# A change to a kernel

A Trainium2 kernel in Tile. Each change is traced through the code before it is run; then its result is given, and at the end why.

## The inputs

The reference program's inputs, by name, type and shape:

~~~text
x: float32 [16, 256, 256]
ctx_1024: float32 [16, 256, 256]
mask_BxSxS2_if1: int32 [16, 256, 256]
L0_attn_in_w: float32 [1024, 256]
L0_attn_conv_w: float32 [512, 1, 4]
L0_attn_conv_b: float32 [512]
L0_attn_xproj_w: float32 [48, 512]
L0_attn_dt_w: float32 [512, 16]
L0_attn_dt_b: float32 [512]
L0_attn_A_log: float32 [512, 16]
L0_attn_D: float32 [512]
L0_attn_out_w: float32 [256, 512]
L0_xattn_Wq: float32 [256, 256]
L0_xattn_bq: float32 [256]
L0_xattn_Wk: float32 [256, 256]
L0_xattn_bk: float32 [256]
L0_xattn_Wv: float32 [256, 256]
L0_xattn_bv: float32 [256]
L0_xattn_Wo: float32 [256, 256]
L0_xattn_bo: float32 [256]
L0_ffn_gate_w: float32 [7, 256]
L0_ffn_expert_bias: float32 [7]
L0_ffn_sw1: float32 [256, 256]
L0_ffn_sb1: float32 [256]
L0_ffn_sw2: float32 [256, 256]
L0_ffn_sb2: float32 [256]
L0_ffn_rw1: float32 [7, 256, 256]
L0_ffn_rb1: float32 [7, 256]
L0_ffn_rw2: float32 [7, 256, 256]
L0_ffn_rb2: float32 [7, 256]
L1_attn_wq: float32 [256, 1024]
L1_attn_wk_down: float32 [256, 64]
L1_attn_wv_down: float32 [256, 64]
L1_attn_wk_up: float32 [32, 128]
L1_attn_wv_up: float32 [32, 128]
L1_attn_wo: float32 [1024, 256]
L1_xattn_Wq: float32 [256, 256]
L1_xattn_bq: float32 [256]
L1_xattn_Wk: float32 [256, 256]
L1_xattn_bk: float32 [256]
L1_xattn_Wv: float32 [256, 256]
L1_xattn_bv: float32 [256]
L1_xattn_Wp: float32 [256, 256]
L1_xattn_bp: float32 [256]
L1_ffn_Wg: float32 [256, 8]
L1_ffn_W1: float32 [8, 256, 512]
L1_ffn_W2: float32 [8, 512, 256]
~~~

## The kernel

This version passes the check below. Parts that the changes do not touch are left out, as marked.

~~~python
from contextlib import ExitStack, nullcontext
import numpy as np
import concourse.bass as bass
import concourse.tile as tile
from concourse import mybir
from concourse.masks import make_causal_mask, make_identity
from concourse._compat import with_exitstack
F32 = mybir.dt.float32
F32R = mybir.dt.float32r
BF16 = mybir.dt.bfloat16
I32 = mybir.dt.int32
U32 = mybir.dt.uint32
AF = mybir.ActivationFunctionType
ALU = mybir.AluOpType
AX = mybir.AxisListType
P = 128
NB, S, D = 16, 256, 256
NI = S // P
KD = D // P
EPS = 1e-5
NEG = -1.0e9
FAR = -1.0e30
# ... lines 23 to 29 stand in the diff
E0, HID0 = 8, 256
H1, NKV, HD1, LAT = 8, 2, 128, 32
E1, HID1 = 8, 512
TB = 2 * S
GB = 8
GT = GB * S
GTT = GT // P
STAGE = 512
ROUND = 1.5 * 2.0**23
class Model:
    def __init__(self, ctx, tc, a):
        self.tc, self.nc, self.a = tc, tc.nc, a
        nc = self.nc
        self.const = ctx.enter_context(tc.tile_pool(name="const", bufs=1))
        self.small = ctx.enter_context(tc.tile_pool(name="small", bufs=3))
        self.dram = ctx.enter_context(
            tc.tile_pool(name="scratch", bufs=2, space=bass.MemoryType.DRAM)
        )
        self.ident = self.const.tile([P, P], F32, name="ident")
        make_identity(nc, self.ident)
# ... lines 50 to 57 left out
        self.steps = self.const.tile([P, GTT], F32, name="steps")
        for t, step, across in ((self.iota, 1, 0), (self.token, P, 1), (self.steps, P, 0)):
# ... lines 60 to 77 left out
        nc.vector.tensor_sub(self.ahead, self.iota, column.to_broadcast([P, P]))
        self.before = self.const.tile([P, P], BF16, name="before")
        nc.vector.tensor_scalar(self.before, self.ahead, 0.0, None, ALU.is_gt)
        self.ident_bf = self.const.tile([P, P], BF16, name="ident_bf")
        nc.vector.tensor_copy(self.ident_bf, self.ident)
        self.far = [self.const.tile([P, P], BF16, name=f"far{n}") for n in range(2)]
        for t, op in zip(self.far, (ALU.is_gt, ALU.is_lt)):
            nc.vector.tensor_scalar(t, self.ahead, 0.0, FAR, op, ALU.mult)
        self.x = [self.const.tile([P, NI, D], F32, name=f"x{b}") for b in range(NB)]
    def open_psum(self, ctx):
        for name, bufs in (("mm", 3), ("s", 3), ("acc", 2)):
            pool = self.tc.tile_pool(name=f"ps_{name}", bufs=bufs, space=bass.MemoryType.PSUM)
            setattr(self, f"ps_{name}", ctx.enter_context(pool))
# ... lines 91 to 95 left out
    def split(self, pool, src, tag):
        hi = pool.tile(list(src.shape), F32R, tag=f"{tag}_hi", name=f"{tag}_hi")
        lo = pool.tile(list(src.shape), F32R, tag=f"{tag}_lo", name=f"{tag}_lo")
        self.nc.scalar.copy(hi, src)
        self.nc.vector.tensor_sub(lo, src, hi.bitcast(F32))
        return hi, lo
    def load_split(self, pool, stage, name):
# ... lines 103 to 109 left out
        for n in range(0, flat[0].shape[1], STAGE):
            here = slice(n, min(n + STAGE, flat[0].shape[1]))
            t = stage.tile([P, STAGE], F32, tag="stage", name="stage")
# ... lines 113 to 116 left out
    def load_split_rows(self, pool, stage, name):
        ap = self.a[name]
        flat = ap.rearrange("e n -> (e n)").unsqueeze(0)
# ... lines 120 to 125 left out
            x = stage.tile([1, step], F32, tag="stage", name="row_in")
# ... lines 127 to 132 left out
    def at(parts, *index):
        return tuple(t[(slice(None), *index)] for t in parts)
# ... lines 135 to 144 left out
    def mm(self, shape):
        return self.ps_mm.tile(shape, F32, tag="mm", name="mm")
# ... lines 147 to 150 left out
    def matmul(self, out, pairs):
        last = len(pairs) - 1
        for n, (lhsT, rhs) in enumerate(pairs):
            self.nc.tensor.matmul(out, lhsT, rhs, start=(n == 0), stop=(n == last))
    def transposed(self, pool, src, tag):
        ps = self.mm([P, KD, NI, P])
        for k in range(KD):
            for i in range(NI):
                self.nc.tensor.transpose(ps[:, k, i, :], src[:, i, k * P : (k + 1) * P], self.ident)
        t = pool.tile([P, KD, S], F32, tag=tag, name=tag)
        self.nc.scalar.copy(t.rearrange("p k t -> p (k t)"), ps.rearrange("p k i t -> p (k i t)"))
        return t
    def layernorm(self, xb):
# ... lines 164 to 172 left out
        for i in range(NI):
            nc.vector.tensor_scalar(
                xb[:, i, :], xb[:, i, :], mv[:, i, 0:1], rstd[:, i : i + 1], ALU.subtract, ALU.mult
            )
    def project_out(self, xb, lhsT, rhs, n, bias=None):
        nc = self.nc
        ps = self.mm([P, NI, D])
# ... lines 180 to 182 left out
        if bias is not None:
            nc.vector.tensor_add(xb, xb, bias.unsqueeze(1).to_broadcast([P, NI, D]))
        self.layernorm(xb)
def tokens(i):
    return slice(i * P, (i + 1) * P)
def interleave(*parts):
    todo = list(parts)
    while todo:
        for p in list(todo):
            if next(p, todo) is todo:
                todo.remove(p)
def weave(*parts):
    todo = [[0, n, p] for p, n in parts]
    while todo:
        now = min(todo, key=lambda t: (t[0] + 0.5) / t[1])
        now[0] += 1
# ... lines 199 to 204 stand in the diff
class Mamba:
    def __init__(self, m, ctx):
        self.m, self.tc, self.nc = m, m.tc, m.nc
        tc, nc, a = m.tc, m.nc, m.a
        w = ctx.enter_context(tc.tile_pool(name="l0a_w", bufs=1))
# ... lines 210 to 217 stand in the diff
        self.ps_mm = ctx.enter_context(tc.tile_pool(name="l0a_mm", bufs=2, space=psum))
        self.in_w, self.cols, self.xproj, self.out_w = [
            m.load(w, f"l0a_{n}") for n in ("in", "cols", "xproj", "out")
        ]
        cols = self.cols
        self.conv_w, self.conv_b, self.skip = cols[:, :, :NTAP], cols[:, :, NTAP], cols[:, :, NTAP + 1]
        self.A = w.tile([P, DC, NST], F32, name="A")
        nc.scalar.activation(self.A, cols[:, :, NTAP + 2 :], AF.Exp)
        nc.vector.tensor_scalar_mul(self.A, self.A, -1.0)
        self.dt_w = w.tile([KS, DI], F32R, name="l0a_dt")
        with tc.tile_pool(name="l0a_stage", bufs=1) as stage:
            dt = stage.tile([KS, DI], F32, name="l0a_dt_in")
            lo = stage.tile([KS, DI], F32R, name="l0a_dt_lo")
            nc.gpsimd.memset(dt, 0.0)
            for at in range(3):
                nc.sync.dma_start(dt[at * TT : at * TT + RANK], a["l0a_dt"])
            for at in range(2):
                nc.sync.dma_start(dt[RANK + at : RANK + at + 1], a["l0a_dtb"])
            nc.scalar.copy(self.dt_w, dt)
            nc.vector.tensor_sub(lo, dt, self.dt_w.bitcast(F32))
            raw, lo = self.dt_w.bitcast(F32), lo.bitcast(F32)
            nc.sync.dma_start(raw[2 * TT : 2 * TT + RANK], lo[2 * TT : 2 * TT + RANK])
            nc.sync.dma_start(raw[RANK + 1 : RANK + 2], lo[RANK + 1 : RANK + 2])
        self.one_at = w.tile([P, 1], F32, name="l0a_one_at")
        both = w.tile([P, 2], F32, name="l0a_both")
        for at in range(2):
            nc.vector.tensor_scalar(
                both[:, at : at + 1], m.ahead[:, 0:1], float(-(RANK + at)), None, ALU.is_equal
            )
        nc.vector.tensor_add(self.one_at, both[:, 0:1], both[:, 1:2])
# ... lines 248 to 264 stand in the diff
                f = (2 * pair + j) * P
# ... lines 266 to 272 stand in the diff
                c = 2 * pair + j
                nc.scalar.activation(
                    u[:, c], ps[:, j], AF.Identity,
                    bias=self.conv_b[:, c : c + 1], scale=self.conv_w[:, c, NTAP - 1 : NTAP],
                )
                for back in range(1, NTAP):
                    nc.vector.scalar_tensor_tensor(
                        u[:, c, back:], ps[:, j, : S - back],
                        self.conv_w[:, c, NTAP - 1 - back : NTAP - back], u[:, c, back:],
# ... lines 282 to 305 stand in the diff
        for c in range(0, DC, 2):
            two = slice(c, c + 2)
            ps = self.mm([P, 2, S])
            for j in range(2):
                f = (c + j) * P
                nc.tensor.matmul(ps[:, j], self.dt_w[:, f : f + P], dt, start=True, stop=True)
            e = self.one.tile([P, 2, S], F32, tag="e", name="e")
            w = self.one.tile([P, 2, S], F32, tag="w", name="w")
            with tc.issue_after(loaded.ins):
                nc.scalar.activation(e, ps, AF.Abs)
            nc.vector.tensor_scalar_max(delta[:, two], ps, 0.0)
            nc.scalar.activation(e, e, AF.Exp, scale=-1.0)
            nc.vector.tensor_scalar_add(w, e, 1.0)
            nc.vector.scalar_tensor_tensor(e, w, 1.0, e, ALU.subtract, ALU.subtract)
            nc.scalar.activation(w, w, AF.Ln)
            nc.gpsimd.tensor_add(delta[:, two], delta[:, two], w)
            nc.gpsimd.tensor_sub(delta[:, two], delta[:, two], e)
            nc.gpsimd.tensor_mul(du[:, two], delta[:, two], u[:, two])
# ... lines 324 to 329 stand in the diff
                nc.tensor.transpose(ps[:, c], du[:, c, tokens(i)], m.ident)
            parts = self.one.tile([P, 2, width], F32R, tag="by_step", name="by_step")
            flat = ps.rearrange("p c d -> p (c d)")
            nc.scalar.copy(parts[:, 0, :DI], flat)
            nc.vector.tensor_sub(parts[:, 1, :DI], flat, parts[:, 0, :DI].bitcast(F32))
            ps = self.mm([P, 2 * NST])
# ... lines 336 to 352 stand in the diff
        for half in range(2):
            t = self.two.tile([KS, NT, TT, HN], F32R, tag="diag", name="diag")
            for i in range(0, NT, NT // 2):
                nc.gpsimd.tensor_tensor(
                    t[:, i : i + NT // 2],
                    self.diagonal.unsqueeze(1).unsqueeze(3).to_broadcast(shape),
                    B[:, i : i + NT // 2, half * HN : (half + 1) * HN]
                    .unsqueeze(2).to_broadcast(shape),
                    ALU.mult,
# ... lines 362 to 409 stand in the diff
        ps = self.mm([P, NI, D])
        for i in range(NI):
            m.matmul(ps[:, i], [(out[:, c, tokens(i)], self.out_w[:, c]) for c in range(DC)])
            yield
        nc.vector.tensor_add(xb, xb, ps)
        m.layernorm(xb)
# ... lines 416 to 422 stand in the diff
    w = ctx.enter_context(tc.tile_pool(name="l0xm_w", bufs=1))
    wq, wk, wv, wo, cols = [m.load(w, f"l0xm_{n}") for n in ("q", "k", "v", "o", "cols")]
    n_rows = H * 32 + D
    rows = w.tile([P, n_rows], F32, name="rows")
    nc.sync.dma_start(rows, a["l0xm_rows"].unsqueeze(0).to_broadcast([P, n_rows]))
    b_v, b_o = rows[:, : H * 32], rows[:, H * 32 :]
    two = ctx.enter_context(tc.tile_pool(name="l0xm_2", bufs=2))
    three = ctx.enter_context(tc.tile_pool(name="l0xm_3", bufs=3))
    groups = H * 32 // P
    tc.keep_in_program_order(m.load_exp_and_ln())
    for b in range(NB):
        ctxT = two.tile([P, KD, S], F32, tag="ctxT", name="ctxT")
        nc.sync.dma_start(ctxT, a["ctxT"][b].rearrange("(k p) t -> p k t", p=P))
        mask = two.tile([P, NI, S], I32, tag="mask", name="mask")
        nc.sync.dma_start(mask, a["mask"][b].rearrange("(i p) k -> p i k", p=P))
        xT = m.transposed(two, m.x[b], "xT")
        qT = two.tile([P, groups, S], F32, tag="qT", name="qT")
        kT = two.tile([P, groups, S], F32, tag="kT", name="kT")
        for pair in range(groups // 2):
            ps_q, ps_k = m.mm([P, 2, S]), m.mm([P, 2, S])
            for j in range(2):
                g = 2 * pair + j
                f = slice(g * P, (g + 1) * P)
                m.matmul(ps_q[:, j, :], [(wq[:, k, f], xT[:, k, :]) for k in range(KD)])
                nc.vector.tensor_scalar(
                    qT[:, g, :], ps_q[:, j, :], cols[:, g : g + 1], DK**-0.5, ALU.add, ALU.mult
# ... lines 449 to 455 left out
        for i in range(NI):
            ps = m.mm([P, H * 32])
            m.matmul(ps, [(ctxT[:, k, tokens(i)], wv[:, k, :]) for k in range(KD)])
            nc.vector.tensor_add(v[:, i, :], ps, b_v)
        oT = two.tile([P, groups, S], F32, tag="oT", name="oT")
        for g in range(groups):
            out = m.acc([P, S])
            for j in range(4):
                r = slice(j * 32, j * 32 + DK)
                ps = m.score([P, NI, S])
                for i in range(NI):
                    m.matmul(ps[:, i, :], [(qT[r, g, tokens(i)], kT[r, g, :])])
                s = three.tile([P, NI, S], F32, tag="s", name="s_sb")
# ... lines 469 to 473 left out
                for i in range(NI):
                    e = two.tile([P, S], F32, tag="e", name="e")
                    nc.scalar.activation(
                        e, s[:, i, :], AF.Exp, bias=top[:, i : i + 1],
# ... lines 478 to 480 left out
                for i in range(NI):
                    nc.vector.tensor_scalar(
                        s[:, i, :], s[:, i, :], top[:, i : i + 1], total[:, i : i + 1],
                        ALU.add, ALU.subtract,
                    )
                ps = m.mm([P, NI, S])
                for kc in range(NI):
                    for i in range(NI):
                        nc.tensor.transpose(ps[:, kc, tokens(i)], s[:, i, tokens(kc)], m.ident)
                pT = three.tile([P, NI, S], F32, tag="pT", name="pT")
                if j % 2:
                    nc.vector.tensor_copy(pT, ps)
                else:
                    nc.scalar.copy(pT, ps)
                f = slice(g * P + j * 32, g * P + (j + 1) * 32)
# ... lines 496 to 500 left out
        m.project_out(
            m.x[b], lambda g, i: oT[:, g, tokens(i)], lambda g: wo[:, g, :], groups, bias=b_o
        )
class LogAttention:
    def __init__(self, m, ctx):
        self.m, self.tc, self.nc = m, m.tc, m.nc
        tc, nc, a = m.tc, m.nc, m.a
        w = ctx.enter_context(tc.tile_pool(name="l0x_w", bufs=1))
        self.one = ctx.enter_context(tc.tile_pool(name="l0x_1", bufs=1))
        self.two = ctx.enter_context(tc.tile_pool(name="l0x_2", bufs=2))
        self.three = ctx.enter_context(tc.tile_pool(name="l0x_3", bufs=3))
        self.four = ctx.enter_context(tc.tile_pool(name="l0x_4", bufs=4))
        self.ready, self.sums, self.banks = {}, {}, 0
        with tc.tile_pool(name="l0x_in", bufs=2) as stage:
# ... lines 515 to 518 left out
        nc.sync.dma_start(self.b_kv, a["l0x_bkv"].unsqueeze(0).to_broadcast([P, 2 * D]))
        self.b_o = w.tile([P, D], F32, name="l0x_bo")
        nc.sync.dma_start(self.b_o, a["l0x_bo"].unsqueeze(0).to_broadcast([P, D]))
# ... lines 522 to 524 left out
        nc.vector.tensor_scalar(head, m.ahead[:, 0:1], -1.0 / DK, -0.5 + 0.5 / DK, ALU.mult, ALU.add)
        nc.vector.tensor_scalar(head, head, ROUND, ROUND, ALU.add, ALU.subtract)
        row = w.tile([P, P], F32, name="l0x_row")
        nc.vector.tensor_scalar(row, m.iota, 1.0 / DK, -0.5 + 0.5 / DK, ALU.mult, ALU.add)
        nc.vector.tensor_scalar(row, row, ROUND, ROUND, ALU.add, ALU.subtract)
        self.same = w.tile([P, P], F32, name="l0x_same")
        nc.vector.tensor_tensor(self.same, row, head.to_broadcast([P, P]), ALU.is_equal)
        self.mine = w.tile([P, KD, 4, 32], F32, name="l0x_mine")
        for k in range(KD):
            nc.vector.tensor_scalar_add(row[:, 0:1], head, float(k * P // DK))
            nc.vector.tensor_tensor(
                self.mine[:, k], m.iota[:, :32].unsqueeze(1).to_broadcast([P, 4, 32]),
                row[:, 0:1].unsqueeze(2).to_broadcast([P, 4, 32]), ALU.is_equal,
# ... lines 538 to 545 left out
    def project(self, b):
# ... lines 547 to 549 left out
        c = self.one.tile([P, KD, S], F32, tag="l0x_c", name="l0x_c")
# ... lines 551 to 555 left out
        parts = [
            pool.tile([P, 2, KD, S], F32R, tag=f"l0x_{n}parts", name=f"l0x_{n}parts")
            for pool, n in ((self.four, "q"), (self.one, "k"))
        ]
        d = m.dram.tile([2, 2, D, S], F32, tag="l0x_qk", name="l0x_qk")
        def send(n):
# ... lines 562 to 565 left out
            for s in range(2):
                for at, part in enumerate((0, 0, 1) if n else (0, 1, 0)):
                    r = slice(s * SLOT + at * DK, s * SLOT + (at + 1) * DK)
# ... lines 569 to 572 left out
        xT = m.transposed(self.two, m.x[b], "l0x_xT")
        yield
        ps = m.mm([P, KD, S])
        for f in range(KD):
            r = slice(f * P, (f + 1) * P)
            nc.tensor.matmul(ps[:, f], self.b_qk[:, 0, r], self.ones, start=True, stop=False)
            for k in range(KD):
                nc.tensor.matmul(
                    ps[:, f], self.wq[:, k, r], xT[:, k], start=False, stop=k == KD - 1
                )
        nc.scalar.mul(parts[0][:, 0], ps, DK**-0.5)
        nc.vector.scalar_tensor_tensor(
            parts[0][:, 1], ps, DK**-0.5, parts[0][:, 0].bitcast(F32), ALU.mult, ALU.subtract
        )
        yield
        send(0)
        ps = m.mm([P, KD, S])
        for f in range(KD):
            r = slice(f * P, (f + 1) * P)
# ... lines 592 to 595 left out
        nc.scalar.copy(parts[1][:, 0], ps)
        nc.vector.tensor_sub(parts[1][:, 1], ps, parts[1][:, 0].bitcast(F32))
        yield
        send(1)
        kv = self.two.tile([P, NI, 2 * D], F32, tag="l0x_tkv", name="l0x_tkv")
        for i in range(NI):
            ps = m.mm([P, 2 * D])
            m.matmul3(
                ps, [(m.at(cT, k, tokens(i)), m.at(self.wkv, k)) for k in range(KD)]
            )
            nc.vector.tensor_add(kv[:, i], ps, self.b_kv)
            yield
        ps = m.mm([P, KD, P + 2])
# ... lines 609 to 620 left out
        nc.vector.tensor_mul(vk, ps[:, :, :P], self.same.unsqueeze(1).to_broadcast([P, KD, P]))
        vsum = self.two.tile([P, KD, P], F32, tag="l0x_vsum", name="l0x_vsum")
        nc.vector.tensor_mul(
            vsum, self.mine.rearrange("p k r h -> p k (r h)"),
            ps[:, :, P : P + 1].to_broadcast([P, KD, P]),
        )
        yield
        ps = m.mm([P, KD, D])
        for k in range(KD):
            nc.tensor.matmul(ps[:, k], vk[:, k], self.wo[:, k], start=True, stop=True)
        g = m.split(self.three, ps, "l0x_g")
        yield
        ps = m.mm([P, D])
        m.matmul(ps, [(vsum[:, k], self.wo[:, k]) for k in range(KD)])
        vo = self.three.tile([P, D], F32R, tag="l0x_vo", name="l0x_vo")
        nc.scalar.copy(vo, ps)
        nc.vector.tensor_sub(vo[64:96], ps[64:96], vo[64:96].bitcast(F32))
        self.ready[b] = parts[0], g, vo
    def attend(self, b):
# ... lines 640 to 643 left out
        for s in range(2):
            for h0 in range(0, HH, 2):
                for i in range(NI):
                    ps = self.bank([P, 2, S])
                    for h in range(h0, h0 + 2):
                        nc.tensor.matmul(
                            ps[:, h - h0], q4[:, s, h, tokens(i)], k4[:, h],
# ... lines 651 to 656 left out
                    for h in range(2):
                        e = self.two.tile([P, S], F32, tag="l0x_e", name="e")
                        nc.scalar.activation(
                            e, ps[:, h], AF.Exp, bias=top[:, i, at + h : at + h + 1],
                            accum_out=total[:, i, at + h : at + h + 1],
                        )
                    yield
        nc.scalar.activation(total, total, AF.Ln)
        nc.vector.tensor_sub(top, top, total)
        three = self.two.tile([P, NI, 4, 32], F32, tag="l0x_three", name="l0x_three")
        hi = m.small.tile([P, NI, H], F32R, tag="l0x_hi", name="l0x_hi")
        nc.gpsimd.memset(three, 0.0)
        nc.vector.tensor_copy(hi, top)
        for at in (0, 2):
            nc.vector.tensor_copy(three[:, :, at, :H], hi.bitcast(F32))
        nc.vector.tensor_sub(three[:, :, 1, :H], top, hi.bitcast(F32))
        ps = m.mm([P, S])
        for i in range(NI):
            nc.tensor.transpose(
                ps[:, tokens(i)], three[:, i].rearrange("p r h -> p (r h)"), m.ident
# ... lines 677 to 680 left out
    def finish(self, b):
        m, nc = self.m, self.nc
        yield
        (parts, g, vo), lT = self.ready.pop(b), self.sums.pop(b)
        ps = m.mm([P, NI, D])
        for i in range(NI):
            m.matmul3(
                ps[:, i],
                [
                    ((parts[:, 0, k, tokens(i)], parts[:, 1, k, tokens(i)]), m.at(g, k))
                    for k in range(KD)
                ],
                stop=False,
            )
            nc.tensor.matmul(ps[:, i], lT[:96, tokens(i)], vo[:96], start=False, stop=True)
        xb = m.x[b]
        yield
        nc.vector.tensor_add(xb, xb, ps)
        nc.gpsimd.tensor_add(xb, xb, self.b_o.unsqueeze(1).to_broadcast([P, NI, D]))
        m.layernorm(xb)
def find_masked(m):
    nc = m.nc
    count = m.const.tile([1, 1], I32, name="masked")
    with m.tc.tile_pool(name="masked", bufs=2) as pool, \
            m.tc.tile_pool(name="masked_1", bufs=1) as one:
        found = one.tile([P, NI, S], F32, name="found")
# ... lines 707 to 711 left out
        row = one.tile([P, 1], F32, name="found_row")
        nc.vector.tensor_reduce(row, found, AX.XY, ALU.max)
        ps = m.mm([1, 2])
# ... lines 715 to 717 left out
def cross_attention(m, ctx):
    la = LogAttention(m, ctx)
    m.tc.keep_in_program_order(m.load_exp_and_ln())
    for n in range(NB + 3):
        parts = (la.finish, 3, 2), (la.attend, 2, 16), (la.project, 0, 8)
# ... lines 723 to 734 left out
class Dispatch:
    def __init__(self, m, place, n_experts):
# ... lines 737 to 741 left out
        iota8 = m.iota[:, :8].unsqueeze(2).to_broadcast([P, 8, GTT])
        for j in range(2):
            nc.vector.tensor_tensor(
                chosen[:, j], place[:, j, :].unsqueeze(1).to_broadcast([P, 8, GTT]), iota8,
# ... lines 746 to 749 left out
        ps = m.score([P, 2, 8, GTT])
# ... lines 751 to 753 left out
        nc.vector.tensor_tensor_scan(
            upto.rearrange("p e t -> p (e t)"), m.keep.rearrange("p e t -> p (e t)"),
            ps[:, 1].rearrange("p e t -> p (e t)"), 0.0, ALU.mult, ALU.add,
# ... lines 757 to 760 left out
        nc.vector.tensor_tensor(
            more, upto[:, :, GTT - 1 :].to_broadcast([P, 8, GTT]),
            m.steps.unsqueeze(1).to_broadcast([P, 8, GTT]), ALU.is_gt,
        )
        nc.vector.tensor_reduce(n_tiles, more, AX.X, ALU.add)
        nc.vector.tensor_tensor_scan(ends, m.ones8, n_tiles, 0.0, ALU.mult, ALU.add)
# ... lines 767 to 769 left out
        nc.vector.tensor_tensor(
            past, m.iota[0:1, :n_owner].unsqueeze(2).to_broadcast(shape),
            ends[0:1, : n_experts - 1].unsqueeze(1).to_broadcast(shape), ALU.is_ge,
        )
        owner = pool.tile([1, n_owner], F32, tag="owner", name="owner")
        nc.vector.tensor_reduce(owner, past, AX.X, ALU.add)
# ... lines 776 to 783 left out
        nc.vector.tensor_add(rank, rank, base.unsqueeze(2).to_broadcast([P, 8, GTT]))
        nc.vector.tensor_mul(chosen, chosen, rank.unsqueeze(1).to_broadcast(wide))
        slot = pool.tile([P, 2, GTT], F32, tag="slot", name="slot")
        nc.vector.tensor_reduce(slot, chosen.rearrange("p j e t -> p j t e"), AX.X, ALU.add)
        self.slot = m.routed.tile([P, 2, GTT], I32, tag="slot_i", name="slot_i")
# ... lines 789 to 791 left out
        nc.vector.tensor_scalar(col, slot, 1.0 / P, -0.5 + 0.5 / P, ALU.mult, ALU.add)
        nc.vector.tensor_scalar(col, col, ROUND, ROUND, ALU.add, ALU.subtract)
        nc.vector.scalar_tensor_tensor(row, col, -float(P), slot, ALU.mult, ALU.add)
        ps = m.score([P, even])
        n_at = 2
        shape = [P, n_at, even]
        for j in range(2):
            for t0 in range(0, GTT, n_at):
                these = slice(t0, t0 + n_at)
                at = m.routed.tile([P, n_at, P], F32R, tag="at", name="at")
                nc.vector.tensor_tensor(
                    at, row[:, j, these].unsqueeze(2).to_broadcast([P, n_at, P]),
                    m.iota.unsqueeze(1).to_broadcast([P, n_at, P]), ALU.is_equal,
# ... lines 805 to 807 left out
                nc.vector.tensor_tensor(
                    put, col[:, j, these].unsqueeze(2).to_broadcast(shape),
                    m.iota[:, :even].unsqueeze(1).to_broadcast(shape), ALU.is_equal,
                )
                nc.vector.tensor_mul(
                    token, put, m.token[:, these].unsqueeze(2).to_broadcast(shape)
# ... lines 814 to 828 left out
class Experts:
    def __init__(self, m, ctx, w1, w2, act, n_routed, weigh, gate=None, biases=None):
        self.m, self.tc, self.nc = m, m.tc, m.nc
        self.w1, self.w2, self.act, self.biases = w1, w2, act, biases
        self.n_routed, self.weigh, self.gate = n_routed, weigh, gate
        self.hid = w1[0].shape[-1]
        tc = self.tc
        m.route = ctx.enter_context(tc.tile_pool(name="route", bufs=1))
        m.routed = ctx.enter_context(tc.tile_pool(name="routed", bufs=2))
        self.two = ctx.enter_context(tc.tile_pool(name="moe_2", bufs=2))
        self.four = ctx.enter_context(tc.tile_pool(name="moe_4", bufs=4))
        self.ended, self.line = [], []
    def fetch(self, job):
# ... lines 842 to 844 left out
        job["rows"] = self.four.tile([P, D], F32, tag="rows", name="rows")
        gather(self.nc, job["rows"], job["x_d"], job["dispatch"].source[:, job["s"] : job["s"] + 1])
    def turn(self, job):
        m, nc = self.m, self.nc
        ps = m.mm([P, KD, P])
        for k in range(KD):
            nc.tensor.transpose(ps[:, k, :], job["rows"][:, k * P : (k + 1) * P], m.ident)
        xT = job["xT"] = m.split(self.two, ps, "xT")
        if "dispatch" not in job:
            m.matmul3(job["logits"], [(m.at(xT, k), m.at(self.gate, k)) for k in range(KD)])
    def first(self, job):
        m, nc = self.m, self.nc
        if "dispatch" in job:
            s, per = job["s"], 4
            if s % per == 0:
                with self.tc.issue_after(self.ended[-1].ins) if self.ended else nullcontext():
# ... lines 861 to 865 left out
        else:
            job["expert"] = slice(self.n_routed, self.n_routed + 1)
        ps = m.mm([P, self.hid])
# ... lines 869 to 872 left out
        m.matmul3(
            ps, [(m.at(job["xT"], k), m.at(self.w1, job["expert"], k)) for k in range(KD)],
# ... lines 875 to 878 left out
    def turn_hidden(self, job):
        m, nc = self.m, self.nc
        n = self.hid // P
        ps = m.score([P, n, P])
        for f in range(n):
            nc.tensor.transpose(ps[:, f, :], job["h"][:, f * P : (f + 1) * P], m.ident)
        job["hT"] = m.split(self.two, ps, "hT")
    def second(self, job):
        m, nc = self.m, self.nc
        ps = m.score([P, D])
# ... lines 889 to 900 left out
        self.ended.append(last)
# ... lines 902 to 908 left out
        else:
            nc.scalar.copy(y, ps)
        nc.sync.dma_start(job["y_d"][job["s"] * P : (job["s"] + 1) * P, :], y)
    def push(self, job=None):
        self.line.insert(0, job)
        steps = ((self.fetch, 0), (self.first, 4), (self.turn, 3), (self.turn_hidden, 5),
                 (self.second, 6))
        for step, behind in steps:
            if behind < len(self.line) and self.line[behind]:
                step(self.line[behind])
# ... lines 919 to 930 left out
    def tokens(self, group):
        return [
            {"b": group["g"] * GB + t // NI, "i": t % NI, "logits": group["logits"][:, t, :]}
            for t in range(GTT)
        ]
# ... lines 936 to 945 left out
    def recall(self, group, n):
        ys = []
        for i in range(NI):
            for j in range(2):
                y = self.four.tile([P, D], F32, tag="y_in", name="y_in")
                t = n * NI + i
                gather(self.nc, y, group["y_d"], group["dispatch"].slot[:, j, t : t + 1])
                ys.append((y, i, group["weight"][:, t, j : j + 1]))
        group["ys"] = ys
    def combine(self, group, n):
        xb = self.m.x[group["g"] * GB + n]
        for y, i, weight in group.pop("ys"):
            self.nc.vector.scalar_tensor_tensor(
                xb[:, i, :], y, weight, xb[:, i, :], ALU.mult, ALU.add
            )
        self.m.layernorm(xb)
    def combine_along(self, group, n, finish):
        at, odd = divmod(n - 8, 3)
        if at in range(GB):
            if odd == 0:
                self.recall(group, at)
            elif odd == 2:
                finish(group, at)
def moe_gelu(m, ctx, w):
    nc = m.nc
    gate, gate_b, w1, b1, w2, b2 = w
    def weigh(group):
# ... lines 973 to 975 left out
        nc.vector.tensor_add(
            logits[:, :, :n], group["logits"][:, :, :n],
            gate_b.unsqueeze(1).to_broadcast([P, GTT, n]),
# ... lines 979 to 982 left out
        nc.vector.tensor_sub(weight, top[:, :, 0:2], top[:, :, 0:1].to_broadcast([P, GTT, 2]))
        nc.scalar.activation(weight, weight, AF.Exp)
        nc.vector.tensor_add(total, weight[:, :, 0:1], weight[:, :, 1:2])
        nc.vector.reciprocal(total, total)
        nc.vector.tensor_mul(weight, weight, total.to_broadcast([P, GTT, 2]))
        group["weight"] = weight
        return place
    ex = Experts(m, ctx, w1, w2, AF.Gelu, E0 - 1, weigh, gate, (b1, b2))
    groups = [ex.begin(g) for g in range(NB // GB)]
    n_pushed = 0
    for group in groups:
        for n, job in enumerate(ex.tokens(group)):
# ... lines 995 to 1008 left out
def moe_relu(m, ctx, w):
    nc = m.nc
    gate, w1, w2 = w
    def weigh(group):
        wide = [P, GTT, E1]
        ps = group["logits"]
# ... lines 1015 to 1017 left out
        nc.vector.tensor_sub(probs, ps, total.to_broadcast(wide))
        nc.scalar.activation(probs, probs, AF.Exp)
        nc.vector.tensor_reduce(total, probs, AX.X, ALU.add)
        nc.vector.reciprocal(total, total)
        nc.vector.tensor_mul(probs, probs, total.to_broadcast(wide))
# ... lines 1023 to 1026 left out
        nc.vector.tensor_mul(weight, top[:, :, 0:2], total.to_broadcast([P, GTT, 2]))
# ... lines 1028 to 1031 left out
    for g in range(NB // GB):
        group = ex.begin(g)
        groups.append(group)
        for n in range(GB):
            xT = m.transposed(ex.two, m.x[g * GB + n], "gT")
            for i in range(NI):
                m.matmul(
                    group["logits"][:, n * NI + i, :],
                    [(xT[:, k, tokens(i)], gate[:, k, :]) for k in range(KD)],
                )
        ex.choose(group)
    def finish(group, n):
        b = group["g"] * GB + n
        ex.combine(group, n)
        nc.sync.dma_start(m.a["out"][b].rearrange("(i p) d -> p i d", p=P), m.x[b])
    for group in groups:
        for n, job in enumerate(ex.slots(group)):
            ex.push(job)
            if group["g"]:
                ex.combine_along(groups[group["g"] - 1], n, finish)
    ex.flush()
    for n in range(GB):
        ex.recall(groups[-1], n)
        finish(groups[-1], n)
SETS = 4
class LatentAttention:
    ROWS = 3 * LAT
    def __init__(self, m, ctx):
        self.m, self.tc, self.nc = m, m.tc, m.nc
        tc, nc, a = m.tc, m.nc, m.a
        w = ctx.enter_context(tc.tile_pool(name="l1a_w", bufs=1))
        self.two = ctx.enter_context(tc.tile_pool(name="l1a_2", bufs=2))
        self.four = ctx.enter_context(tc.tile_pool(name="l1a_4", bufs=4))
        self.ready = {}
        self.three = ctx.enter_context(tc.tile_pool(name="l1a_3", bufs=3))
        with tc.tile_pool(name="l1a_in", bufs=1) as stage:
# ... lines 1068 to 1077 left out
            for h in range(H1):
                r = slice(h % 4 * LAT, (h % 4 + 1) * LAT)
# ... lines 1080 to 1087 left out
    def project(self, b):
        m, nc = self.m, self.nc
        ps = m.mm([P, KD, S])
        for k in range(KD):
            for i in range(NI):
                nc.tensor.transpose(ps[:, k, tokens(i)], m.x[b][:, i, k * P : (k + 1) * P], m.ident)
        xT = m.split(self.two, ps, "xT")
        yield
        parts = self.two.tile([P, 2, 3, S], F32R, tag="l1a_parts", name="l1a_parts")
        ps = m.mm([P, 2, S])
        for g in range(2):
            m.matmul3(
                ps[:, g, :],
                [(m.at(self.wq, k, slice(g * P, (g + 1) * P)), m.at(xT, k)) for k in range(KD)],
            )
        nc.scalar.copy(parts[:, 0, 0:2, :], ps)
        nc.vector.tensor_sub(parts[:, 1, 0:2, :], ps, parts[:, 0, 0:2, :].bitcast(F32))
        yield
        ps = m.mm([P, S])
        m.matmul3(ps, [(m.at(self.down, k), m.at(xT, k)) for k in range(KD)])
        r = slice(0, NKV * LAT)
        nc.scalar.copy(parts[r, 0, 2, :], ps[r])
        nc.vector.tensor_sub(parts[r, 1, 2, :], ps[r], parts[r, 0, 2, :].bitcast(F32))
        yield
        vT = self.two.tile([P, S], F32, tag="l1a_vT", name="l1a_vT")
        r = slice(NKV * LAT, 2 * NKV * LAT)
        nc.scalar.copy(vT[r], ps[r])
        ps = m.mm([P, NI, NKV * LAT])
        for i in range(NI):
            nc.tensor.transpose(ps[:, i, :], vT[r, tokens(i)], m.ident[r, r])
        v = self.four.tile([P, NI, NKV * LAT], F32, tag="l1a_v", name="l1a_v")
        nc.vector.tensor_copy(v, ps)
        yield
# ... lines 1121 to 1129 left out
        for at, n in enumerate((0, 1, 0)):
            r = slice(at * LAT, (at + 1) * LAT)
            nc.sync.dma_start(q4[r], q_d[n].rearrange("(h l) t -> l h t", l=LAT))
        for at, n in enumerate((0, 0, 1)):
            r = slice(at * LAT, (at + 1) * LAT)
            nc.sync.dma_start(k4[r], k_d[n].rearrange("(h l) t -> l h t", l=LAT))
        self.ready[b] = self.q4[b % SETS], self.k4[b % SETS], v
    def maxima(self, b):
        m, nc = self.m, self.nc
        q4, k4, _ = self.ready[b]
        r = slice(0, self.ROWS)
        top = m.small.tile([P, NI, H1], F32, tag="l1a_top", name="top")
        for g in range(2):
            for i in range(NI):
                per = 4 // (i + 1)
                for h0 in range(4 * g, 4 * g + 4, per):
                    n = (i + 1) * P
                    ps = m.score([P, per, n])
                    for h in range(h0, h0 + per):
                        nc.tensor.matmul(
                            ps[:, h - h0, :], q4[r, h, tokens(i)], k4[r, h // 4, :n],
# ... lines 1151 to 1161 left out
        parts = m.small.tile([P, NI, 2, H1], F32, tag="l1a_max", name="l1a_max")
# ... lines 1163 to 1166 left out
        ps = m.mm([2 * H1, S])
# ... lines 1168 to 1220 left out
        ps = m.mm([P, NI, D])
# ... lines 1222 to 1239 left out
class ReshapedAttention:
    ROWS = 3 * DK
    def __init__(self, m, ctx):
# ... lines 1243 to 1245 left out
        self.two = ctx.enter_context(tc.tile_pool(name="l1x_2", bufs=2))
        self.one = ctx.enter_context(tc.tile_pool(name="l1x_1", bufs=1))
        self.ready = {}
        with tc.tile_pool(name="l1x_in", bufs=2) as stage:
# ... lines 1250 to 1264 left out
        for tiles, value in zip(self.raw, (0.0, 1.0)):
# ... lines 1266 to 1270 left out
    def project(self, b):
        m, nc, a = self.m, self.nc, self.m.a
        parts = self.one.tile([P, 2, 2, KD, S], F32R, tag="l1x_parts", name="l1x_parts")
# ... lines 1274 to 1286 left out
        ps = m.mm([P, KD, S])
# ... lines 1288 to 1290 left out
        xT = m.split(self.one, ps, "l1x_T")
# ... lines 1292 to 1304 left out
        for n, t in enumerate((q4, k4)):
            raw = self.raw[n][0]
            from_d = d[n].rearrange("n (c d) t -> n d c t", d=DK)
            for s in range(2):
                both, again = (0, 2) if n == 0 else (1, 0)
# ... lines 1310 to 1323 left out
        ps = m.mm([P, NI, D])
# ... lines 1325 to 1330 left out
        self.ready[b] = (
            q4.rearrange("p s t c -> p s (t c)"), k4.rearrange("p t c -> p (t c)"), v
        )
# ... lines 1334 to 1356 left out
        parts = m.small.tile([P, NI, 2, H], F32, tag="l1x_max", name="l1x_max")
# ... lines 1358 to 1361 left out
        ps = m.mm([2 * H, S])
# ... lines 1363 to 1442 left out
def load_l0f(m, ctx):
# ... lines 1444 to 1446 left out
    with m.tc.tile_pool(name="stage", bufs=3) as stage:
        gate, w1, w2 = [m.load_split(w, stage, f"l0f_{n}") for n in ("gate", "w1", "w2")]
        b1, b2 = [m.load_split_rows(w, stage, f"l0f_{n}") for n in ("b1", "b2")]
    return gate, gate_b, w1, b1, w2, b2
def load_l1f(m, ctx):
    w = ctx.enter_context(m.tc.tile_pool(name="w_l1f", bufs=1))
    gate = m.load(w, "l1f_gate")
    with m.tc.tile_pool(name="stage", bufs=3) as stage:
# ... lines 1455 to 1492 left out
    for at in range(3):
# ... lines 1494 to 1593 left out
~~~

## The check

Each version is built for the chip and then run in the instruction-level simulator with its race detector on. The run must end, and the outputs must be finite and agree with the reference within bounds. A version can fail by a data race, a semaphore race, a deadlock, NaN or inf, wrong values, a read of memory that it has not written, or a refusal by the build. The simulator fills memory that was never written with NaN and refuses most reads of bytes that still belong to an earlier tile. Tile gives a tile its slot at its first write; tiles of one tag take their slots in the order in which the code first writes them, while other ready work may be reordered; a deadlock over slots is found when the kernel is built. The race detector takes semaphore waits and drains, with what follows from them, as order. Queue order serves between TensorE's matmuls and transposes, except in the row-tile case below; on another engine it does not order a compute instruction's write after an earlier compute instruction's read, whatever the distance. It also counts as data races, when nothing orders them, two engines on one PSUM bank and 32-partition quadrant, reads included; two matmuls from different row tiles of one tiling mode into one bank and quadrant; and two Pool instructions in which different Q7 cores both read or both write the same 16 partitions, the cores being counted from each operand's start partition. A wait on an engine's compute instruction covers its earlier compute instructions. Most reads of SBUF or PSUM bytes last written under another tensor's name are refused, padding included.

## Change 1, to the kernel above

~~~diff
--- before.py
+++ after.py
@@ -23,7 +23,6 @@
 LOW = -3.0e38
 DI, NST, RANK, NTAP = 512, 16, 16, 4
 DC = DI // P
-NG = 4
 H, DK = 16, 16
 HH = H // 2
 SLOT = 64
@@ -199,6 +198,7 @@
         if next(now[2], todo) is todo:
             todo.remove(now)
 HN = NST // 2
+ND = 5
 TT = 32
 NT = S // TT
 KS = 3 * TT
@@ -210,8 +210,8 @@
         self.one = ctx.enter_context(tc.tile_pool(name="l0a_1", bufs=1))
         self.two = ctx.enter_context(tc.tile_pool(name="l0a_2", bufs=2))
         self.three = ctx.enter_context(tc.tile_pool(name="l0a_3", bufs=3))
-        self.four = ctx.enter_context(tc.tile_pool(name="l0a_4", bufs=4))
-        self.five = ctx.enter_context(tc.tile_pool(name="l0a_5", bufs=5))
+        self.six = ctx.enter_context(tc.tile_pool(name="l0a_6", bufs=6))
+        self.eight = ctx.enter_context(tc.tile_pool(name="l0a_8", bufs=8))
         psum = bass.MemoryType.PSUM
         self.ps_in = ctx.enter_context(tc.tile_pool(name="l0a_in", bufs=1, space=psum))
         self.ps_y = ctx.enter_context(tc.tile_pool(name="l0a_y", bufs=1, space=psum))
@@ -248,17 +248,15 @@
         self.diagonal = w.tile([KS, TT], F32, name="l0a_diagonal")
         for at in range(3):
             nc.sync.dma_start(self.diagonal[at * TT : (at + 1) * TT], m.ident[:TT, :TT])
-        self.n_products = 0
         self.ready, self.done = {}, {}
     def mm(self, shape):
         return self.ps_mm.tile(shape, F32, tag="mm", name="mm")
     def gates(self, b):
         m, tc, nc, a = self.m, self.tc, self.nc, self.m.a
-        xT = self.two.tile([P, KD, S], F32, tag="xT", name="xT")
+        xT = self.one.tile([P, KD, S], F32, tag="xT", name="xT")
         nc.sync.dma_start(xT, a["xT"][b].rearrange("(k p) t -> p k t", p=P))
-        u = self.two.tile([P, DC, S], F32, tag="u", name="u")
-        gate = self.two.tile([P, DC, S], F32, tag="gate", name="gate")
-        silus = []
+        both = self.two.tile([P, 2, DC, S], F32, tag="both", name="both")
+        u, gate = both[:, 0], both[:, 1]
         for pair in range(DC):
             ps = self.mm([P, 2, S])
             for j in range(2):
@@ -266,7 +264,7 @@
                 m.matmul(ps[:, j], [(self.in_w[:, k, f : f + P], xT[:, k]) for k in range(KD)])
             if 2 * pair >= DC:
                 c = 2 * pair - DC
-                silus.append(nc.scalar.activation(gate[:, c : c + 2], ps, AF.Silu))
+                nc.scalar.copy(gate[:, c : c + 2], ps)
                 yield
                 continue
             for j in range(2):
@@ -282,24 +280,22 @@
                         ALU.mult, ALU.add,
                     )
             yield
-        silus.append(nc.scalar.activation(u, u, AF.Silu))
-        with ExitStack() as behind:
-            for silu in silus:
-                behind.enter_context(tc.issue_after(silu.ins))
+        silu = nc.scalar.activation(both, both, AF.Silu)
+        with tc.issue_after(silu.ins):
             loaded = m.load_exp_and_ln()
         ps = self.mm([P, S])
         m.matmul(ps, [(self.xproj[:, c], u[:, c]) for c in range(DC)])
-        dt = self.two.tile([KS, S], F32R, tag="dt", name="dt")
+        dt = self.one.tile([KS, S], F32R, tag="dt", name="dt")
         nc.scalar.activation(dt, ps[:KS], AF.Identity, bias=self.one_at[:KS])
         nc.vector.tensor_sub(dt[TT : 2 * TT], ps[TT : 2 * TT], dt[TT : 2 * TT].bitcast(F32))
-        bc = self.two.tile([P, S], F32, tag="bc", name="bc")
+        bc = self.one.tile([P, S], F32, tag="bc", name="bc")
         nc.scalar.copy(bc[KS:], ps[KS:])
         c_d = m.dram.tile([NST, S], F32, tag="c_d", name="c_d")
         nc.sync.dma_start(c_d, bc[KS + NST :])
         C = []
-        for q in range(0, NST, NG):
-            C.append(self.five.tile([P, NG, S], F32, tag="C", name="C"))
-            nc.sync.dma_start(C[-1], c_d[q : q + NG].unsqueeze(0).to_broadcast([P, NG, S]))
+        for q in range(0, NST, HN):
+            C.append(self.three.tile([P, ND, S], F32, tag="C", name="C"))
+            nc.sync.dma_start(C[-1], c_d[q : q + ND].unsqueeze(0).to_broadcast([P, ND, S]))
         yield
         delta = self.two.tile([P, DC, S], F32, tag="delta", name="delta")
         du = self.one.tile([P, DC, S], F32, tag="du", name="du")
@@ -324,6 +320,7 @@
             yield
         width = DI + NST
         d = m.dram.tile([2, S, width], F32, tag="by_step", name="by_step")
+        C_by_step = self.two.tile([P, NI, NST], F32, tag="C_by_step", name="C_by_step")
         for i in range(NI):
             ps = self.mm([P, DC, P])
             for c in range(DC):
@@ -336,17 +333,25 @@
             nc.tensor.transpose(ps, bc[KS:, tokens(i)], m.ident[KS:, KS:])
             nc.vector.tensor_copy(parts[:, 0, DI:], ps[:, :NST])
             nc.vector.tensor_sub(parts[:, 1, DI:], ps[:, :NST], parts[:, 0, DI:].bitcast(F32))
+            nc.vector.tensor_copy(C_by_step[:, i], ps[:, NST:])
             nc.sync.dma_start(
                 d[:, tokens(i)].rearrange("n p w -> p n w"), parts.bitcast(F32)
             )
             yield
-        steps = self.two.tile([KS, NT, DI], F32R, tag="steps", name="steps")
+        steps = [
+            self.six.tile([KS, NT, P], F32R, tag="steps", name="steps") for c in range(DC)
+        ]
         B = self.two.tile([KS, NT, NST], F32, tag="B", name="B")
         by_tile = d.rearrange("n (i p) w -> n p i w", p=TT)
         for at in range(3):
             r = slice(at * TT, (at + 1) * TT)
-            nc.sync.dma_start(steps[r].bitcast(F32), by_tile[at % 2, :, :, :DI])
             nc.sync.dma_start(B[r], by_tile[at // 2, :, :, DI:])
+        for c in range(DC):
+            for at in range(3):
+                r = slice(at * TT, (at + 1) * TT)
+                nc.sync.dma_start(
+                    steps[c][r].bitcast(F32), by_tile[at % 2, :, :, c * P : (c + 1) * P]
+                )
         yield
         diag = []
         shape = [KS, NT // 2, TT, HN]
@@ -362,48 +367,70 @@
                 )
                 yield
             diag.append(t)
-        self.ready[b] = u, gate, delta, steps, diag, C
+        self.ready[b] = u, gate, delta, steps, diag, C, C_by_step
     def scan(self, b):
         m, nc = self.m, self.nc
-        u, gate, delta, steps, diag, C = self.ready.pop(b)
+        u, gate, delta, steps, diag, C, C_by_step = self.ready.pop(b)
         y = self.ps_y.tile([P, DC, S], F32, tag="y", name="y")
+        yT = self.one.tile([P, NI, DI], F32, tag="yT", name="yT")
         for half in range(2):
+            turned = []
             for c in range(DC):
                 ps = self.ps_in.tile([P, S, HN], F32, tag="in", name="in")
                 for i in range(NT):
                     nc.tensor.matmul(
-                        ps[:, i * TT : (i + 1) * TT], steps[:, i, c * P : (c + 1) * P],
-                        diag[half][:, i], start=i % 2 == 0, stop=i % 2 == 1,
+                        ps[:, i * TT : (i + 1) * TT], steps[c][:, i], diag[half][:, i],
+                        start=i % 2 == 0, stop=i % 2 == 1,
                     )
-                for n0 in range(0, HN, NG):
-                    decay = self.three.tile([P, NG, S], F32, tag="decay", name="decay")
-                    h = self.four.tile([P, NG, S], F32, tag="h", name="h")
-                    for n in range(NG):
-                        at = half * HN + n0 + n
-                        nc.scalar.activation(
-                            decay[:, n], delta[:, c], AF.Exp, scale=self.A[:, c, at : at + 1]
+                h = self.three.tile([P, ND, S], F32, tag="h", name="h")
+                turn = self.six.tile([P, HN - ND, S], F32, tag="turn", name="turn")
+                turned.append(turn)
+                for n in range(HN):
+                    at = half * HN + n
+                    decay = self.eight.tile([P, S], F32, tag="decay", name="decay")
+                    nc.scalar.activation(
+                        decay, delta[:, c], AF.Exp, scale=self.A[:, c, at : at + 1]
+                    )
+                    nc.vector.tensor_tensor_scan(
+                        h[:, n] if n < ND else turn[:, n - ND], decay, ps[:, :, n], 0.0,
+                        ALU.mult, ALU.add,
+                    )
+                    if n == ND - 1:
+                        nc.gpsimd.tensor_mul(h, h, C[half])
+                        for n in range(ND):
+                            nc.tensor.matmul(
+                                y[:, c], m.ident, h[:, n], start=half + n + c % 2 == 0,
+                                stop=False,
+                            )
+                yield
+            for n in range(ND, HN):
+                at = half * HN + n
+                for i in range(NI):
+                    ps = self.mm([P, DC, P])
+                    for c in range(DC):
+                        nc.tensor.transpose(ps[:, c], turned[c][:, n - ND, tokens(i)], m.ident)
+                    ps = ps.rearrange("p c d -> p (c d)")
+                    scale = C_by_step[:, i, at : at + 1]
+                    if at == ND:
+                        nc.vector.tensor_scalar_mul(yT[:, i], ps, scale)
+                    else:
+                        nc.vector.scalar_tensor_tensor(
+                            yT[:, i], ps, scale, yT[:, i], ALU.mult, ALU.add
                         )
-                        nc.vector.tensor_tensor_scan(
-                            h[:, n], decay[:, n], ps[:, :, n0 + n], 0.0, ALU.mult, ALU.add
-                        )
-                    engine = nc.gpsimd if self.n_products % 5 in (0, 2) else nc.vector
-                    self.n_products += 1
-                    engine.tensor_tensor(h, h, C[(half * HN + n0) // NG], ALU.mult)
-                    for n in range(NG):
-                        first = half == 0 and n0 + n == 0
-                        nc.tensor.matmul(
-                            y[:, c], m.ident, h[:, n], start=first and c % 2 == 0,
-                            stop=half == 1 and n0 + n == HN - 1 and c % 2 == 1,
-                        )
-                    yield
+                yield
+        for c in range(DC):
+            for i in range(NI):
+                nc.tensor.matmul(
+                    y[:, c, tokens(i)], yT[:, i, c * P : (c + 1) * P], m.ident,
+                    start=False, stop=c % 2 == 1 and i == NI - 1,
+                )
         nc.sync.dma_start(m.x[b], m.a["x"][b].rearrange("(i p) d -> p i d", p=P))
-        out = self.one.tile([P, DC, S], F32, tag="y", name="y_sb")
         for c in range(DC):
             nc.vector.scalar_tensor_tensor(
-                out[:, c], u[:, c], self.skip[:, c : c + 1], y[:, c], ALU.mult, ALU.add
-            )
-            nc.gpsimd.tensor_mul(out[:, c], out[:, c], gate[:, c])
-        self.done[b] = out
+                u[:, c], u[:, c], self.skip[:, c : c + 1], y[:, c], ALU.mult, ALU.add
+            )
+            nc.gpsimd.tensor_mul(u[:, c], u[:, c], gate[:, c])
+        self.done[b] = u
     def finish(self, b):
         m, nc = self.m, self.nc
         out, xb = self.done.pop(b), m.x[b]
@@ -416,7 +443,7 @@
 def mamba(m, ctx):
     mb = Mamba(m, ctx)
     for n in range(NB + 2):
-        parts = (mb.finish, 2, 3), (mb.scan, 1, 16), (mb.gates, 0, 14)
+        parts = (mb.finish, 2, 3), (mb.scan, 1, 14), (mb.gates, 0, 19)
         weave(*[(p(n - lag), k) for p, lag, k in parts if 0 <= n - lag < NB])
 def masked_attention(m, ctx):
     tc, nc, a = m.tc, m.nc, m.a
~~~

### Trace

1. The diff, hunk by hunk.
- Constants: `NG = 4` goes, `ND = 5` comes; HN = 8.
- Pools: `four`/`five` become `six`/`eight`. PSUM pools stay `l0a_in` (1), `l0a_y` (1), `l0a_mm` (2).
- `gates`: `xT`, `dt`, `bc` move to one slot. `u` and `gate` become halves of one tile, tag `both`, two slots. One Silu covers both. C tiles become [P,5,S] in three slots.
- `C_by_step` is added. `steps` splits into four [96,8,128] tiles in six slots.
- `scan`: states 0 to 4 of each half are multiplied and summed in PSUM. States 5 to 7 are transposed through `mm`, summed into `yT`, and transposed back into `y`.
- The result overwrites `u`; `self.done[b] = u` replaces the separate `out` tile.
- `mamba`: weave counts become 3, 14, 19.

2. SBUF space, per partition. Before, the changed pools held about 81 KiB (`two`), 20 (C), 12 (decay), 16 (h) and 16 (`one`), about 145. After: `two` 41, `one` 20, C and h 30, steps 24 and turn 18, decay 8, about 141. Usage falls. PSUM: `in` is 256 x 8 x 4 = 8 KiB (4 banks), `y` 4 KiB (2 banks), `mm` 2 slots of one bank, so 8 banks exactly.

3. Are the accumulation flags right? `start=half + n + c % 2 == 0` parses as `(half + n + (c % 2)) == 0`, true only at half 0, n 0, c 0 or 2. y[:,0:2] is one bank and y[:,2:4] the next, so each bank has one start. The Trainium skill's PSUM page says that a matmul without `first_mm` overwrites where the bit is clear; c = 1 therefore overwrites its clear columns and later ones add. The last matmuls, c = 1 and 3 with i = 1, carry stop. This closes.

4. Does the inner `for n in range(ND)` disturb the outer loop? It leaves n = 4, which is also the outer value, and the outer iterator supplies 5 next. `turn[:, n - ND]` gets indices 0, 1, 2 at n = 5, 6, 7. Harmless.

5. Are the C indices right? q takes 0 and 8, with rows 0..4 and 8..12, and `C[half]` multiplies exactly those states. `C_by_step[:, i, at]` supplies 5..7 and 13..15, from `ps[:, NST:]`, columns 16..31 of the transposed `bc[KS:]`, the rows also sent by `bc[KS + NST :]`. At at = 5 `yT` is first written by `tensor_scalar_mul`, for both i. Every other state adds. Right.

6. Operands: GpSimd takes h, C, u and gate, all SBUF. VectorE takes one PSUM tensor with SBUF partners. Transposing yT [token, channel] through the identity gives [channel, token], matching y. No illegal operand appears.

7. How long does `both` live? Previously `u` was last read in `scan`, and `finish` read the separate `out`. Now `self.done[b] = u`, and `finish` does `m.matmul(ps[:, i], [(out[:, c, tokens(i)], ...)])`. So `both(b)` is held until the matmuls of `finish(b)`. It has two slots. In round n, `gates(n)`, `scan(n-1)` and `finish(n-2)` run together. At n = 2, both(0) and both(1) hold the slots, so the first write of both(2) waits for the matmuls of `finish(0)`.

8. Question: can `finish(0)` go ahead without both(2)? Its output is `ps = self.mm([P, NI, D])`, tag `mm`, two slots, shared with `gates`. First writes within a tag follow code order, so the weave decides.
Keys `(t + 0.5) / count`: gates 0.026, 0.079, 0.132, 0.184; scan 0.036, 0.107, 0.179; finish 0.167.
Order in round 2: gates, scan, gates, scan, gates, finish.

9. What do those steps take from `mm`?
- Gates step 1, pair 0: matmuls write mm tile g0; `nc.scalar.activation(u[:, c], ps[:, j], ...)` and the `scalar_tensor_tensor` taps read it and write both(2).
- Gates step 2, pair 1: tile g1, again read only into `u`.
- Gates step 3, pair 2: `2 * pair >= DC` is 4 >= 4; tile g2 gets matmuls, then `nc.scalar.copy(gate[:, c : c + 2], ps)`.
- The two scan steps are c = 0 and 1 of half 0; they use `in`, `h`, `turn`, `decay`, no `mm`.
- Finish step 1: tile F.
So code order is g0, g1, g2, F.

10. Following the slots once earlier `mm` tiles are released: g0 and g1 take both. g2 can be written only after g0 or g1 is released. Each is released only after its activation and taps, whose output is both(2). both(2) gets a slot only when both(0) is released. both(0) is released only after finish(0) writes F. F comes after g2 in the tag. The cycle is g2 -> g0 or g1 -> both(2) -> both(0) -> F -> g2.

11. Could anything break the cycle? An early release of both(0) is impossible, since `out` is its first half and is the stationary operand of all matmuls into F. Reordering other ready work does not help, because F precedes g2 in no legal order. A third `mm` slot does not exist: `bufs=2`. In the earlier code the Silu inputs had `u` slots freed by the end of `scan(0)`, whose instructions all precede round 2, so g0 drained freely.

12. The other pools, briefly. `turn`: half 1 tile 2 waits for the half 0 transposes, which are earlier in code. `C`: second tile of gates(b+1) waits for half 0 of scan(b), which needs no later C. `steps`: six slots, four per sequence, released c by c through half 1 of the scan, which does not need the later steps. None of these adds an independent cycle visible here.

13. Weighing: arithmetic, flags, space and operands hold. The cycle of step 10 arises at round 2 on every schedule, since it rests on slot counts and the fixed first-write order. It would be found while the kernel is being built, before any value is computed. The forecast is a deadlock over the slots of `both` and `mm`.

Verdict before the run: it deadlocks (chance of passing: 4 in 100).

### Result

The version deadlocked.

~~~text
DeadlockException: Deadlock detected!
Tile row_in_9672 (needed by I-9674, InstDMACopy from kernel.py::127) is waiting for a slot of tag 'stage' of pool 'l0x_in' (bufs=2); all of that tag's slots are held by stage_9664, stage_9667.
Tile xT_1478 (needed by I-1479, InstDMACopy from kernel.py::257) is waiting for a slot of tag 'xT' (without tag= or offset=, a tile's tag is its name) of pool 'l0a_1' (bufs=1); all of that tag's slots are held by xT_893.
Tile both_895 (needed by I-901, InstActivation from kernel.py::272) is waiting for a slot of tag 'both' (without tag= or offset=, a tile's tag is its name) of pool 'l0a_2' (bufs=2); all of that tag's slots are held by both_186, both_331.
Tile mm_1006 (needed by I-1007, InstMatmult from kernel.py::153) is waiting for a slot of tag 'mm' (without tag= or offset=, a tile's tag is its name) of pool 'l0a_mm' (bufs=2); all of that tag's slots are held by mm_896, mm_952.
Tile in_1372 (needed by I-1373, InstMatmult from kernel.py::381) is waiting for a slot of tag 'in' (without tag= or offset=, a tile's tag is its name) of pool 'l0a_in' (bufs=1); all of that tag's slots are held by in_1330.
Tile turn_1340 (needed by I-1364, InstTensorScalarPtr from kernel.py::394) is waiting for a slot of tag 'turn' (without tag= or offset=, a tile's tag is its name) of pool 'l0a_6' (bufs=6); all of that tag's slots are held by turn_1027, turn_1092, turn_1253, turn_1297, turn_921, turn_975.
Tile decay_1404 (needed by I-1405, InstActivation from kernel.py::391) is waiting for a slot of tag 'decay' (without tag= or offset=, a tile's tag is its name) of pool 'l0a_8' (bufs=8); all of that tag's slots are held by decay_1362, decay_1365, decay_1368, decay_1383, decay_1386, decay_1389, decay_1392, decay_1395.
If the tiles on a line above must be live at the same time, raise bufs= for their tag or give some of them another tag.
  line 1617, in kernel: with tile.TileContext(nc, schedule_with_timeline_sim=True) as tc:
~~~

## Trying a fix

Step 10 found it. `both_895` is both(2), held off by both(0) and both(1), `both_186` and `both_331`; `mm_896` and `mm_952` are g0 and g1, and `mm_1006` is g2. The trigger is `self.done[b] = u`; the result needs storage outside `both`.

~~~diff
--- before.py
+++ after.py
@@ -426,10 +426,11 @@
                 )
         nc.sync.dma_start(m.x[b], m.a["x"][b].rearrange("(i p) d -> p i d", p=P))
+        out = self.one.tile([P, DC, S], F32, tag="yT", name="y_sb")
         for c in range(DC):
             nc.vector.scalar_tensor_tensor(
-                u[:, c], u[:, c], self.skip[:, c : c + 1], y[:, c], ALU.mult, ALU.add
-            )
-            nc.gpsimd.tensor_mul(u[:, c], u[:, c], gate[:, c])
-        self.done[b] = u
+                out[:, c], u[:, c], self.skip[:, c : c + 1], y[:, c], ALU.mult, ALU.add
+            )
+            nc.gpsimd.tensor_mul(out[:, c], out[:, c], gate[:, c])
+        self.done[b] = out
     def finish(self, b):
         m, nc = self.m, self.nc
~~~

The last reads of both(0) now lie in `scan(0)`, before round 2, so g0 and g1 drain and F gets a slot. Tag `yT` holds 4 KiB for either tile, so space stays equal. New waits: yT(1) waits for the matmuls of `finish(0)`, whose F precedes the scan's transposes in `mm`; `y_sb` waits for yT's matmuls into `y`. Neither closes a cycle. Values or races that the deadlock hid remain the risk. Chance of passing: 84 in 100.

The patched version passed the check.

The pass bears out the release of both(0) inside `scan(0)` and shows that the new waits close no cycle; the patched version was not run on a chip. It cures the fault and gives up writing the result over `u`. Sharing tag `yT` keeps the space equal, but scan(b+1) now writes its first `yT` only after the matmuls of finish(b), an order that a tag of its own would spare. No other printed place needs mending.

## Why change 1 failed

The check's rule decides the case: tiles of one tag are first written in code order. A later stage's `mm` tile therefore cannot pass earlier ones, even when its own inputs are ready. Before the change `u` was last read in scan, and finish read a separate `out`, so the first writes of `u` in gates did not wait for finish.

On a chip. The build stops while the instructions are being ordered, so no program exists and nothing reaches a chip.

On a chip. The build stops while the instructions are being ordered, so no program exists and nothing reaches a chip.

The trace in hindsight. The forecast was right. Step 10 decided it, built on the longer life of `both` in step 7 and the weave keys in step 8, which recompute as 0.5/19, 1.5/19 and 2.5/19 against 0.5/3. The space sums of step 2, about 145 and 141 KiB, also recount. The failing version stopped before it computed a value, so its result left steps 3 to 5 unsettled; the patched version keeps those lines and passed.

To carry over. When a change makes a result live in a rotating tile until a later pipeline stage, check whether a tile that this stage must write before it can release the result, in PSUM or in SBUF, comes, in code order of its tag, after tiles whose draining needs the next slot of that rotating tile.
